# A change to a kernel

A Trainium2 kernel in raw Bass. Each change is traced through the code before it is run; then its result is given, and at the end why.

## The inputs

From the reference program:

~~~python
kernel_name = 'mk_prb_d1_jaxref_r8_7db5b9'
~~~

The reference program's inputs, by name, type and shape:

~~~text
L0_attn_hidden_states: float32 [16, 256, 256]
L0_attn_w_dkv: float32 [128, 256]
L0_attn_w_q: float32 [256, 256]
L0_attn_w_uk: float32 [256, 128]
L0_attn_w_uv: float32 [256, 128]
L0_attn_w_o: float32 [256, 256]
L0_ffn_gate_w: float32 [16, 256]
L0_ffn_expert_gate_up: float32 [16, 352, 256]
L0_ffn_expert_down: float32 [16, 256, 176]
L0_ffn_shared_gate_up: float32 [1408, 256]
L0_ffn_shared_down: float32 [256, 704]
L0_ffn_shared_gate_vec: float32 [1, 256]
~~~

## The kernel

This version passes the check below. Parts that the changes do not touch are left out, as marked.

~~~python
from contextlib import ExitStack
import numpy as np
import concourse.bass as bass
from concourse import mybir
F32 = mybir.dt.float32
F16 = mybir.dt.float16
BF16 = mybir.dt.bfloat16
U32 = mybir.dt.uint32
I32 = mybir.dt.int32
ALU = mybir.AluOpType
ACT = mybir.ActivationFunctionType
AX_X = mybir.AxisListType.X
P = 128
B, S, H = 16, 256, 256
TOK = B * S
HEADS, HD, KV = 16, 16, 128
E, TOPK, I, SI = 16, 4, 176, 704
KC = H // P
GT = 512
NG = TOK // GT
TT = GT // P
BG = GT // S
NF = -(-SI // P)
TILES = TOK // P
SLOT_TILES = (TOK * TOPK + E * (P - 1)) // P
PRE = 1
U = 4
SLOT_TILES = -(-SLOT_TILES // U) * U
NR = E + 1
EPS = 1e-5
NEWTON = 4
LN_STEPS = 4 + 3 * NEWTON
GU = 2 * I
EW = KC * GU + 2 * H
FW = 2 * KC * P + H
W_F = E * EW
W_Q = W_F + NF * FW
W_DKV = W_Q + KC * H
W_UKV = W_DKV + KC * KV
W_O = W_UKV + 2 * H
W_R = W_O + KC * H
RPAD = 32
W_ALL = W_R + KC * RPAD
CH = 2 * FW
SMALL = [(W_ALL - CH, CH), (W_Q, W_ALL - CH - W_Q)]
SHARED = [(c, CH) for c in range(W_F, W_Q, CH)]
assert NF % 2 == 0 and EW <= CH and len(SMALL) == 2 and E == 2 * NG
XS, WS = 16.0, 256.0
XW = XS * WS
QS = 4.0
SC = QS * QS * HD ** 0.5
PS = 1024.0
SLOPE = 0.0625
NEG = -(2.0 ** 100)
UNITS = 12
QT = S // P
BANK_S, BANK_T, BANK_O, BANK_X = (0, 1, 2), (3, 4), 5, (6, 7)
LAG_T, LAG_LO, LAG_V = 2, 3, 4
def unit(u):
    if u < 4:
        return 0, [2 * (4 * (u // 2) + j) + u % 2 for j in range(4)], 1
    u -= 4
    return 1, [2 * (2 * (u // 2) + j) + u % 2 for j in range(2)], 2
def lagged(n, s, lag):
    if isinstance(n, int) and (n * UNITS + s - lag < 0 or n * UNITS + s - lag >= B * UNITS):
        return None
    return (s - lag) % UNITS
def build(nc, x, wall, ident, mask, auxq, auxk, iota, tri, tids, jrow, out):
# ... lines 69 to 71 left out
    xn_d = nc.dram_tensor("xn_d", (TOK, H), F32, kind="Internal").ap()
    xn_v = xn_d.rearrange("(g t p) h -> g p t h", p=P, t=TT)
    base_d = nc.dram_tensor("base_d", (B, P, QT * H), F32, kind="Internal").ap()
    ids_d = nc.dram_tensor("ids_d", (P * SLOT_TILES, 1), I32, kind="Internal").ap()
    y_d = nc.dram_tensor("y_d", (SLOT_TILES * P, H), F32, kind="Internal").ap()
    with ExitStack() as ctx:
        def sb(name, shape, dt=F32):
            return ctx.enter_context(nc.sbuf_tensor(name, shape, dt))
        def sem(name):
            return ctx.enter_context(nc.semaphore(name))
        bank = [ctx.enter_context(nc.psum_tensor(f"bank{i}", [P, 512], F32)) for i in range(8)]
        bank16 = [b[:, :].bitcast(F16) for b in bank]
        whi = sb("whi", [P, W_ALL], F16)
        wlo = sb("wlo", [P, W_ALL], F16)
        xhi = sb("xhi", [P, KC, TOK], F16)
        xlo = sb("xlo", [P, KC, TOK], F16)
# ... lines 88 to 104 left out
        def view(at, shape, dt=F32):
            n = int(np.prod(shape))
            n32 = n if dt in (F32, I32, U32) else n // 2
            v = arena[:, at:at + n32]
            if dt != F32:
                v = v.bitcast(dt)
            names = "abcd"[:len(shape)]
            if len(shape) > 1:
                v = v.rearrange(f"p ({' '.join(names)}) -> p {' '.join(names)}", **dict(zip(names[1:], shape[1:])))
            return v, at + n32
# ... lines 115 to 161 left out
        pthi, a = view(a, [4, 4 * P], F16)
        ptlo, a = view(a, [4, 4 * P], F16)
        onat, a = view(a, [2, QT, H])
        ohi, a = view(a, [KC, S], F16)
        olo, a = view(a, [KC, S], F16)
        hx, a = view(a, [2, 2 * P])
        firsts, b = view(a, [E])
        jr, b = view(b, [SLOT_TILES])
        ge, b = view(b, [SLOT_TILES, E])
        xg, a = view(a, [U, H])
        idc, a = view(a, [U], I32)
        xgh, a = view(a, [2, KC * P], F16)
        xgl, a = view(a, [2, KC * P], F16)
        sg, a = view(a, [2, I])
        hth, a = view(a, [2, 2 * P], F16)
        htl, a = view(a, [2, 2 * P], F16)
        yb, a = view(a, [U, H])
        baser, a = view(0, [TT, H])
        yout, a = view(a, [TT, H])
        yg, a = view(a, [TT, TOPK, H])
        idy, a = view(a, [TT, TOPK], I32)
        sgs, a = view(a, [2, GT])
        hf, a = view(a, [2, GT])
        hhi, a = view(a, [2, GT], F16)
        hlo, a = view(a, [2, GT], F16)
        acc, a = view(a, [TT, 2, H])
        const_in = sem("const_in")
        w_in = [sem(f"w_in{i}") for i in range(2)]
        whi_done = sem("whi_done")
        small_done = sem("small_done")
        wlo_done = sem("wlo_done")
        prep = sem("prep")
        zero_done = sem("zero_done")
        x_in = sem("x_in")
        xs_done = sem("xs_done")
        ln_stat = sem("ln_stat")
        stat_done = sem("stat_done")
        xn_done = sem("xn_done")
        xt_ps = sem("xt_ps")
        xhi_done = sem("xhi_done")
        xlo_done = sem("xlo_done")
        rt_ps = sem("rt_ps")
        lg_done = sem("lg_done")
        rt_step = sem("rt_step")
        top_done = sem("top_done")
        e4_done = sem("e4_done")
        pl_step = sem("pl_step")
        pre_done = sem("pre_done")
        te_step = sem("te_step")
        pos_ps = sem("pos_ps")
        place_done = sem("place_done")
        copy_done = [sem(f"copy_done{i}") for i in range(2)]
        idc_done = sem("idc_done")
        idy_done = sem("idy_done")
        scat = [sem(f"scat{i}") for i in range(2)]
        ids_in = sem("ids_in")
        aux_done = sem("aux_done")
        xres_in = sem("xres_in")
        c_ps = sem("c_ps")
        chi_done = sem("chi_done")
        clo_done = sem("clo_done")
# ... lines 223 to 253 left out
        sg_done = sem("sg_done")
        h_done = sem("h_done")
        th_ps = sem("th_ps")
        hth_done = sem("hth_done")
        htl_done = sem("htl_done")
        y_ps = sem("y_ps")
        y_done = [sem(f"y_done{i}") for i in range(2)]
        ys_done = [sem(f"ys_done{i}") for i in range(U)]
# ... lines 262 to 274 left out
        block = ctx.enter_context(nc.Block())
        def cols(off, n, m):
            return whi[:, off + n * m:off + (n + 1) * m], wlo[:, off + n * m:off + (n + 1) * m]
        def link(eng, sem_, base_, ins, n):
            ins.then_inc(sem_, 1)
            eng.wait_ge(sem_, base_ + n)
        def attention(eng, step, extra, drain):
            def batch(n, half):
                for s in range(UNITS):
                    step(n, s, half, extra)
            for s in range(UNITS):
                extra(-1, s, 1)
            batch(0, 0)
            with eng.Fori(0, (B - 2) // 2) as i:
                batch(2 * i + 1, 1)
                batch(2 * i + 2, 0)
            batch(B - 1, 1)
            for s in range(drain):
                step(B, s, 0, lambda n, s, half: None)
            for s in range(UNITS):
                extra(B, s, 0)
        def expert_rounds(eng, steps):
            last = SLOT_TILES // U
            def take(i, u, k):
                n = i * U + u - k
                r = i if u >= k else i - 1
                if steps[k] is None or (isinstance(i, int) and not 0 <= n < SLOT_TILES):
                    return
                steps[k](*((n, (u - k) % U, r) if k == 3 else (n, (u - k) % U)))
# ... lines 304 to 314 left out
        def _(sp):
            for s, n in ((xs_done, 16), (wlo_done, 2), (o_used, 1), (bs_done, 16),
                         (tx_ps, U), (xgl_done, 2), (h_done, 2), (htl_done, 2), (y_done[0], 1), (y_done[1], 1),
                         *((s, 16) for s in ys_done), (f_done, 2), (d_used, 4), (tok_done, 4), (out_done, 16)):
                sp.sem_inc(s, n)
            sp.dma_start(xin, x_v[0]).then_inc(x_in, 16)
            for dst, src in ((idf[:, :], ident), (maskf[:, :], mask), (iot[:, :], iota), (trif[:, :], tri),
                             (aux[:, 0], auxq), (aux[:, 1], auxk), (tid[:, :], tids), (jr[0:1, :], jrow)):
                sp.dma_start(dst, src).then_inc(const_in, 16)
            for n, (c, m) in enumerate(SMALL):
                sp.dma_start(stage[n][:, 0:m], wall[:, c:c + m]).then_inc(w_in[n], 16)
            sp.wait_ge(small_done, 2)
            def expert_weights(g):
                for u in range(2):
                    sp.wait_ge(wlo_done, 2 * g + u + 1)
                    sp.dma_start(stage[u][:, 0:EW], wall[:, bass.ds((2 * g + u) * EW, EW)]).then_inc(w_in[u], 16)
            with sp.Fori(0, NG - 1) as g:
                expert_weights(g)
# ... lines 333 to 338 left out
            for n, (c, m) in enumerate(SHARED):
                sp.wait_ge(wlo_done, n + 1 + E)
                sp.dma_start(stage[n % 2][:, 0:m], wall[:, c:c + m]).then_inc(w_in[n % 2], 16)
            sp.wait_ge(zero_done, 1)
# ... lines 343 to 347 left out
                sp.wait_ge(base_done, n + 1)
                sp.dma_start(base_d[n].rearrange("p (t h) -> p t h", t=QT), base).then_inc(bs_done, 16)
                sp.dma_start(xres, xb_v[n + 1]).then_inc(xres_in, 16)
            sp.wait_ge(base_done, B)
            sp.dma_start(base_d[B - 1].rearrange("p (t h) -> p t h", t=QT), base).then_inc(bs_done, 16)
            sp.wait_ge(bs_done, 16 * B + 16)
            base_v = base_d.rearrange("(g b) p h -> g p b h", b=BG)
            baser_v = baser.rearrange("p (b t) h -> p b (t h)", b=BG)
            sp.dma_start(baser_v, base_v[0]).then_inc(base_in, 16)
            with sp.Fori(0, SLOT_TILES // U) as i:
                for u in range(U):
                    sp.wait_ge(y_done[u % 2], i * (U // 2) + u // 2 + 2)
                    sp.dma_start(y_d.rearrange("(j p) h -> j p h", p=P)[i * U + u], yb[:, u]).then_inc(ys_done[u], 16)
            with sp.Fori(0, NG - 1) as g:
                sp.wait_ge(d_used, g * TT + 8)
                sp.dma_start(baser_v, base_v[g + 1]).then_inc(base_in, 16)
                sp.wait_ge(tok_done, g * TT + 8)
                sp.dma_start(out_v[g], yout).then_inc(out_done, 16)
            sp.wait_ge(tok_done, NG * TT + 4)
            sp.dma_start(out_v[NG - 1], yout).then_inc(out_done, 16)
            sp.wait_ge(out_done, 16 * NG + 16)
        @block.gpsimd
        def _(pool):
            nc.gpsimd.memset(ids[:, :], 0).then_inc(zero_done, 1)
            def weights_lo(count, u, c, m):
                pool.wait_ge(whi_done, count)
                nc.gpsimd.tensor_tensor(wlo[:, c], stage[u][:, 0:m], whi[:, c], ALU.subtract).then_inc(wlo_done, 1)
            with pool.Fori(0, NG) as g:
                for u in range(2):
                    weights_lo(2 * g + u + 3, u, bass.ds((2 * g + u) * EW, EW), EW)
            for n, (c, m) in enumerate(SHARED):
                weights_lo(n + 3 + E, n % 2, slice(c, c + m), m)
            pool.wait_ge(place_done, 2)
            pool.wait_ge(zero_done, 17)
            def scatter(i):
                for u in range(2):
                    t = 2 * i + (u - 2)
                    if not isinstance(i, int):
                        pool.wait_ge(scat[u], i * 64 - 64)
                    nc.gpsimd.tensor_copy(idp[:, u, 0:TOPK], place[:, bass.ds(t * TOPK, TOPK)])
                    nc.gpsimd.tensor_copy(idp[:, u, TOPK:TOPK + 1], tid[:, bass.ds(t, 1)]).then_inc(copy_done[u], 1)
                    pool.wait_ge(zero_done, 17)
                    pool.wait_ge(copy_done[u], i)
                    for k in range(TOPK):
                        nc.gpsimd.indirect_dma_start(ids_d, bass.IndirectOffsetOnAxis(idp[:, u, k:k + 1], 0),
                                                     idp[:, u, TOPK:TOPK + 1], None).then_inc(scat[u], 16)
            scatter(1)
            with pool.Fori(2, TILES // 2 + 1) as i:
                scatter(i)
            width = E
            while width > 1:
                width //= 2
                pool.wait_ge(te_step, E.bit_length() - width.bit_length())
                nc.gpsimd.tensor_tensor(ge[0:1, :, 0:width], ge[0:1, :, 0:width], ge[0:1, :, width:2 * width],
                                        ALU.add).then_inc(te_step, 1)
            pool.wait_ge(te_step, E.bit_length())
            nc.gpsimd.tensor_scalar(texp[:, :], ge[0:1, :, 0], float(EW), float(-EW), ALU.mult, ALU.add).then_inc(te_step, 1)
            pool.wait_ge(te_step, E.bit_length() + 1)
            for i in range(2):
                pool.wait_ge(scat[i], 64 * TILES // 2)
            nc.gpsimd.dma_start(ids[:, :], ids_d.rearrange("(p j) a -> p (j a)", p=P)).then_inc(ids_in, 16)
            pool.wait_ge(ids_in, 16)
            pool.wait_ge(xs_done, 16 * NG + 16)
            with pool.Fori(0, SLOT_TILES // U) as i:
                for u in range(U):
                    pool.wait_ge(tx_ps, i * U + u + 1)
                    nc.gpsimd.tensor_copy(idc[:, u:u + 1], ids[:, bass.ds(i * U + u, 1)]).then_inc(idc_done, 1)
                    pool.wait_ge(zero_done, 17)
                    pool.wait_ge(idc_done, i * U + u + 1)
                    nc.gpsimd.indirect_dma_start(xg[:, u], None, xn_d,
                                                 bass.IndirectOffsetOnAxis(idc[:, u:u + 1], 0)).then_inc(xg_in[u], 16)
            for u in range(U):
                pool.wait_ge(ys_done[u], 16 * SLOT_TILES // U + 16)
            with pool.Fori(0, NG) as g:
                for t in range(TT):
                    pool.wait_ge(tok_done, g * TT + t + 1)
                    nc.gpsimd.tensor_copy(idy[:, t], slot[:, bass.ds((g * TT + t) * TOPK, TOPK)]).then_inc(idy_done, 1)
                    pool.wait_ge(zero_done, 17)
                    pool.wait_ge(idy_done, g * TT + t + 1)
                    for k in range(TOPK):
                        nc.gpsimd.indirect_dma_start(yg[:, t, k], None, y_d,
                                                     bass.IndirectOffsetOnAxis(idy[:, t, k:k + 1], 0)).then_inc(yg_in[t], 16)
        @block.scalar
        def _(act):
            def weights_hi(count, u, c, m):
                act.wait_ge(w_in[u], count)
                nc.scalar.activation(whi[:, c], stage[u][:, 0:m], ACT.Copy, scale=WS)
                nc.scalar.activation(stage[u][:, 0:m], stage[u][:, 0:m], ACT.Copy, scale=WS).then_inc(whi_done, 1)
            for n, (c, m) in enumerate(SMALL):
                act.wait_ge(w_in[n], 16)
                nc.scalar.activation(whi[:, c:c + m], stage[n][:, 0:m], ACT.Copy, scale=WS).then_inc(whi_done, 1)
            with act.Fori(0, NG) as g:
                for c in range(KC):
                    act.wait_ge(xt_ps, g * KC + c + 1)
                    nc.scalar.activation(xhi[:, c, bass.ds(g * GT, GT)], bank[c][:, :], ACT.Copy, scale=XS)\
                      .then_inc(xhi_done, 1)
                for u in range(2):
                    weights_hi(g * 16 + 32, u, bass.ds((2 * g + u) * EW, EW), EW)
            for n, (c, m) in enumerate(SHARED):
                if n == 1:
                    act.wait_ge(top_done, NG)
                    nc.scalar.activation(e4, d4, ACT.Exp, scale=1.0 / XW)
                    nc.scalar.activation(tz, zs[:, :, 0], ACT.Tanh, scale=0.5 / XW).then_inc(e4_done, 1)
                weights_hi(16 * (2 + NG + n // 2), n % 2, slice(c, c + m), m)
            act.wait_ge(aux_done, 1)
            def exps(n, u):
                qt, heads, nk = unit(u)
                act.wait_ge(bias_done, n * UNITS + u + 1)
                sc = bank[BANK_S[u % 3]][:, :].rearrange("p (h k) -> p h k", k=nk * P)
                pr = prob[:, u % 3].rearrange("p b k -> p (b k)").rearrange("p (h k) -> p h k", k=nk * P)
                for j in range(len(heads)):
                    last = nc.scalar.activation(pr[:, j], sc[:, j], ACT.Exp, bias=nbias[:, u % 3, j:j + 1], scale=1.0 / SC)
                last.then_inc(exp_done, 1)
            def extra(n, s, half):
# ... lines 462 to 464 left out
                if s == 0 and here:
                    act.wait_ge(c_ps, m + 1)
                    nc.scalar.activation(chi, bank[BANK_X[1]][:, 0:S], ACT.Copy, scale=XS / XW).then_inc(chi_done, 1)
                if s == 1 and here:
                    act.wait_ge(q_ps, m + 1)
                    src = bank[BANK_X[0]][:, :].rearrange("p (h a d) -> p h a d", a=1, d=HD)
                    nc.scalar.activation(qs.rearrange("p t h (a d) -> p (t h) a d", a=4)[:, :, 0:3:2],
                                         src.broadcast_to([P, QT * HEADS, 2, HD]), ACT.Copy,
                                         scale=QS / XW).then_inc(qhi_done, 1)
                if s in (3, 4) and here:
                    t = s - 3
# ... lines 476 to 480 left out
                    nc.scalar.activation(vs[:, to * QT + t, :, 0:HD], x_[:, H:2 * H].rearrange("p (h d) -> p h d", d=HD),
                                         ACT.Copy, scale=XS / XW).then_inc(kvhi_done, 1)
                if s in (7, 9) and here:
                    t = (s - 7) // 2
# ... lines 485 to 491 left out
            def step(n, s, half, extra):
                if s:
                    extra(n, s - 1, half)
                if lagged(n, s, LAG_T) is not None:
                    act.wait_ge(pt_ps, n * UNITS + s - LAG_T + 1)
                    nc.scalar.activation(pthi[:, (s - LAG_T) % 4], bank[BANK_T[(s - LAG_T) % 2]][:, :], ACT.Copy,
                                         scale=PS).then_inc(pthi_done, 1)
                if lagged(n, s, 0) is not None:
                    exps(n, s)
            attention(act, step, extra, LAG_T)
            def rows_hi(n, u):
                act.wait_ge(tx_ps, n + 1 + U)
                nc.scalar.activation(xgh[:, u % 2], bank[u % 2][:, 0:2 * P], ACT.Copy, scale=XS).then_inc(xgh_done, 1)
            def silu(n, u):
                act.wait_ge(gu_ps, n + 1)
                nc.scalar.activation(sg[:, u % 2], bank[2 + u % 2][:, 0:I], ACT.Silu, scale=1.0 / XW).then_inc(sg_done, 1)
            def inner_hi(n, u):
                act.wait_ge(th_ps, n + 1)
                nc.scalar.activation(hth[:, u % 2], bank[4 + u % 2][:, 0:2 * P], ACT.Copy).then_inc(hth_done, 1)
            def rows_out(n, u, rounds):
                if u % 2:
                    return
                act.wait_ge(y_ps, n + 1)
                act.wait_ge(ys_done[u], rounds * 16 + 16)
                nc.scalar.activation(yb[:, u], bank[6][:, 0:H], ACT.Copy, scale=1.0 / XW).then_inc(y_done[0], 1)
            steps = (rows_hi, silu, inner_hi, rows_out)
            expert_rounds(act, steps)
# ... lines 519 to 526 left out
        def _(dve):
            V = nc.vector
            def norm(g):
# ... lines 530 to 540 left out
                def step(ins):
                    nonlocal n
                    n += 1
                    link(dve, ln_stat, g * LN_STEPS, ins, n)
# ... lines 545 to 553 left out
                for t in range(TT):
                    V.tensor_scalar(xn[:, t], xin[:, t], mv[:, t, 0:1], rstd[:, t:t + 1],
                                    ALU.subtract, ALU.mult).then_inc(xn_done, 1)
            STEPS = 4
            def top(g):
                dve.wait_ge(rt_ps, g + 1)
                n = 0
                def step(ins):
                    nonlocal n
                    n += 1
                    link(dve, rt_step, g * STEPS, ins, n)
# ... lines 565 to 587 left out
            def rows_turned_lo(g):
                for c in range(KC):
                    dve.wait_ge(xhi_done, g * KC + c + 1)
                    V.scalar_tensor_tensor(xlo[:, c, bass.ds(g * GT, GT)], bank[c][:, :], XS, xhi[:, c, bass.ds(g * GT, GT)],
                                           ALU.mult, ALU.subtract).then_inc(xlo_done, 1)
            norm(0)
            dve.wait_ge(const_in, 16 * 8)
# ... lines 595 to 614 left out
            def step(ins):
                nonlocal done
                done += 1
                link(dve, pl_step, 0, ins, done)
# ... lines 619 to 658 left out
            step(V.tensor_copy(slk, ti))
            V.scalar_tensor_tensor(place[:, :], pf, float(SLOT_TILES), slk, ALU.mult, ALU.add).then_inc(place_done, 1)
            dve.wait_ge(place_done, 1)
            dve.wait_ge(xs_done, 16 * NG + 16)
            dve.wait_ge(wlo_done, 2 + E + len(SHARED))
            V.memset(vs[:, :, :, HD:HD + 1], 1.0)
            V.memset(qs[:, :, :, 48:64], 0.0)
# ... lines 666 to 671 left out
            def tile_out(n, qt, half):
                dve.wait_ge(pv_ps, n * UNITS + (12 if qt else 4))
                o = bank[BANK_O][:, :].rearrange("p (h c) -> p h c", h=HEADS)
                V.reciprocal(rrec[:, qt].rearrange("p (h a) -> p h a", a=1), o[:, :, HD:HD + 1]).then_inc(rrec_done, 1)
                dve.wait_ge(rrec_done, n * QT + qt + 1)
                V.tensor_tensor(onat[:, half, qt].rearrange("p (h d) -> p h d", d=HD), o[:, :, 0:HD],
                                rrec[:, qt].rearrange("p (h a) -> p h a", a=1).broadcast_to([P, HEADS, HD]),
                                ALU.mult).then_inc(o_used, 1)
            def row_max(n, u):
                qt, heads, nk = unit(u)
                dve.wait_ge(s_ps, n * UNITS + u + 1)
                V.tensor_reduce(nmax[:, u % 3, 0:len(heads)],
                                bank[BANK_S[u % 3]][:, :].rearrange("p (h k) -> p h k", k=nk * P),
                                AX_X, ALU.max, negate=True).then_inc(max_done, 1)
            def bias(n, u):
                heads = unit(u)[1]
                dve.wait_ge(max_done, n * UNITS + u + 1)
                V.tensor_scalar(nbias[:, u % 3, 0:len(heads)], nmax[:, u % 3, 0:len(heads)], 1.0 / SC, None,
                                ALU.mult).then_inc(bias_done, 1)
            def extra(n, s, half):
                m = n + 1
# ... lines 693 to 695 left out
                if s == 0 and here:
                    dve.wait_ge(chi_done, m + 1)
                    V.scalar_tensor_tensor(clo, bank[BANK_X[1]][:, 0:S], XS / XW, chi, ALU.mult, ALU.subtract)\
                     .then_inc(clo_done, 1)
                if s == 1 and here:
                    dve.wait_ge(qhi_done, m + 1)
                    qv = qs.rearrange("p t h d -> p (t h) d")
                    V.scalar_tensor_tensor(qv[:, :, HD:2 * HD], bank[BANK_X[0]][:, :].rearrange("p (h d) -> p h d", d=HD),
                                           QS / XW, qv[:, :, 0:HD], ALU.mult, ALU.subtract).then_inc(qlo_done, 1)
                if s in (3, 4) and here:
                    t = s - 3
                    x_ = bank[BANK_X[1 - t]]
                    dve.wait_ge(kvhi_done, m * QT + t + 1)
                    V.scalar_tensor_tensor(ks[:, t, :, 2 * HD:3 * HD], x_[:, 0:H].rearrange("p (h d) -> p h d", d=HD),
                                           QS / XW, ks[:, t, :, 0:HD], ALU.mult, ALU.subtract)
                    v = vs[:, to * QT + t]
                    V.scalar_tensor_tensor(v[:, :, HD + 2:2 * HD + 2], x_[:, H:2 * H].rearrange("p (h d) -> p h d", d=HD),
                                           XS / XW, v[:, :, 0:HD], ALU.mult, ALU.subtract).then_inc(kvlo_done, 1)
                if s in (6, 10) and here:
                    t = (s - 6) // 4
# ... lines 716 to 718 left out
                if s == 5 and before:
                    dve.wait_ge(ohi_done, n)
                    V.scalar_tensor_tensor(olo.rearrange("p c q -> p (c q)"), bank[BANK_X[1]][:, :], 1.0,
                                           ohi.rearrange("p c q -> p (c q)"), ALU.mult, ALU.subtract).then_inc(olo_done, 1)
                if s == 8 and before:
                    dve.wait_ge(xres_in, n * 16)
                    dve.wait_ge(bs_done, n * 16)
                    dve.wait_ge(wo_ps, n)
                    V.scalar_tensor_tensor(base.rearrange("p t h -> p (t h)"), bank[BANK_X[0]][:, :], 1.0 / XW,
                                           xres.rearrange("p t h -> p (t h)"), ALU.mult, ALU.add).then_inc(base_done, 1)
            def step(n, s, half, extra):
                if lagged(n, s, 0) is not None:
                    row_max(n, s)
                if s in (7, 11):
                    extra(n, s - 1, half)
                if lagged(n, s, 0) is not None:
                    bias(n, s)
                if lagged(n, s, LAG_LO) is not None:
                    dve.wait_ge(pthi_done, n * UNITS + s - LAG_LO + 1)
                    V.scalar_tensor_tensor(ptlo[:, (s - LAG_LO) % 4], bank[BANK_T[(s - LAG_LO) % 2]][:, :], PS,
                                           pthi[:, (s - LAG_LO) % 4], ALU.mult, ALU.subtract).then_inc(ptlo_done, 1)
                v = lagged(n, s, LAG_V)
                if v == 3:
                    tile_out(n, 0, half)
                if v == 11:
                    tile_out(n - 1, 1, 1 - half)
                if s and s not in (7, 11):
                    extra(n, s - 1, half)
            V.tensor_tensor(ge[0:1], jr[0:1, :].rearrange("p (j a) -> p j a", a=1).broadcast_to([1, SLOT_TILES, E]),
                            firsts[0:1].rearrange("p (a e) -> p a e", a=1).broadcast_to([1, SLOT_TILES, E]),
                            ALU.is_ge).then_inc(te_step, 1)
            attention(dve, step, extra, LAG_V)
            def rows_lo(n, u):
                dve.wait_ge(xgh_done, n + 1)
                V.scalar_tensor_tensor(xgl[:, u % 2], bank[u % 2][:, 0:2 * P], XS, xgh[:, u % 2], ALU.mult,
                                       ALU.subtract).then_inc(xgl_done, 1)
            def inner(n, u):
                dve.wait_ge(sg_done, n + 1)
                V.scalar_tensor_tensor(hx[:, u % 2, 0:I], bank[2 + u % 2][:, I:2 * I], XS / XW, sg[:, u % 2],
                                       ALU.mult, ALU.mult).then_inc(h_done, 1)
            def inner_lo(n, u):
                dve.wait_ge(hth_done, n + 1)
                V.scalar_tensor_tensor(htl[:, u % 2], bank[4 + u % 2][:, 0:2 * P], 1.0, hth[:, u % 2], ALU.mult,
                                       ALU.subtract).then_inc(htl_done, 1)
            def rows_out(n, u, rounds):
                if u % 2 == 0:
                    return
                dve.wait_ge(y_ps, n + 1)
                dve.wait_ge(ys_done[u], rounds * 16 + 16)
                V.tensor_scalar(yb[:, u], bank[7][:, 0:H], 1.0 / XW, None, ALU.mult).then_inc(y_done[1], 1)
            expert_rounds(dve, (rows_lo, inner, inner_lo, rows_out))
            def shared_inner(g, f):
                dve.wait_ge(silu_done, g * NF + f + 1)
                dve.wait_ge(u_ps, g * NF + f + 1)
                V.scalar_tensor_tensor(hf[:, f % 2], bank[2 * (f % 2) + 1][:, :], XS / XW, sgs[:, f % 2],
                                       ALU.mult, ALU.mult).then_inc(f_done, 1)
                dve.wait_ge(fhi_done, g * NF + f + 1)
                V.tensor_tensor(hlo[:, f % 2], hf[:, f % 2], hhi[:, f % 2], ALU.subtract).then_inc(flo_done, 1)
            def shared_out(g):
                dve.wait_ge(base_in, g * 16 + 16)
                dve.wait_ge(d_ps, g * NF + NF)
                for t in range(TT):
                    V.scalar_tensor_tensor(acc[:, t, 0], bank[4 + t // 2][:, (t % 2) * H:(t % 2 + 1) * H],
                                           sgate[:, bass.ds(g * TT + t, 1)], baser[:, t], ALU.mult,
                                           ALU.add).then_inc(d_used, 1)
            def expert_sum(g, t):
                tk = g * TT + t
                if t == 0:
                    dve.wait_ge(out_done, g * 16 + 16)
                dve.wait_ge(yg_in[t], g * 64 + 64)
                dve.wait_ge(d_used, tk + 5)
                for k in range(TOPK):
                    if k:
                        dve.wait_ge(acc_done, (TOPK - 1) * tk + k)
                    dst = yout[:, t] if k == TOPK - 1 else acc[:, t, (k + 1) % 2]
                    ins = V.scalar_tensor_tensor(dst, yg[:, t, k], cw4[:, bass.ds(tk, 1), k].rearrange("p a -> p a"),
                                                 acc[:, t, k % 2], ALU.mult, ALU.add)
                    ins.then_inc(tok_done if k == TOPK - 1 else acc_done, 1)
            for f in range(NF):
# ... lines 798 to 808 left out
        def _(pe):
            mm = nc.tensor.matmul
            def three(dst, pairs, start=True, stop=True, **more):
                n = 0
                for (lh, ll), (rh, rl) in pairs:
                    for a, b in ((lh, rh), (lh, rl), (ll, rh)):
                        last = mm(dst, a, b, start=start and n == 0, stop=stop and n == 3 * len(pairs) - 1, **more)
                        n += 1
                return last
            pe.wait_ge(prep, 1)
            pe.wait_ge(small_done, 2)
            with pe.Fori(0, NG) as g:
# ... lines 821 to 827 left out
                for t in range(TT):
                    ts = bass.ds(g * GT + t * P, P)
                    last = three(bank[2][:, t * RPAD:t * RPAD + NR],
                                 [((xhi[:, k, ts], xlo[:, k, ts]), [w[:, 0:NR] for w in cols(W_R, k, RPAD)]) for k in range(KC)])
                last.then_inc(rt_ps, 1)
            pe.wait_ge(pre_done, 1)
            mm(bank[0][:, :], onesh[:, :], pre[:, PRE, 0:TILES * E], start=True, stop=False)
            mm(bank[0][:, :], trih[:, :], msk.rearrange("p t e -> p (t e)"), start=False, stop=True)
            mm(bank[1][:, 0:E], onesh[:, :], pre[:, PRE, TILES * E:], start=True, stop=True).then_inc(pos_ps, 1)
            pe.wait_ge(aux_done, 1)
            def scores(n, u, half):
                qt, heads, nk = unit(u)
                dst = bank[BANK_S[u % 3]][:, :].rearrange("p (h k) -> p h k", k=nk * P)
                if u == 0:
                    pe.wait_ge(qT_done, n * QT + QT)
# ... lines 843 to 846 left out
                for j, h in enumerate(heads):
                    r = 64 * (h % 2)
                    last = mm(dst[:, j], qT[r:r + 64, h // 2, b0 + qt * P:b0 + (qt + 1) * P],
                              kT[r:r + 64, h // 2, b0:b0 + nk * P],
                              start=j == 0, stop=False, skip_group_check=True)
                last = mm(dst[:, :, (nk - 1) * P:nk * P], idb[:, :],
                          maskb[:, :].rearrange("p (a k) -> p a k", a=1).broadcast_to([P, len(heads), P]),
                          start=False, stop=True, skip_group_check=True)
                last.then_inc(s_ps, 1)
            def transpose_probs(n, s):
                m = s - LAG_T
                pe.wait_ge(exp_done, n * UNITS + m + 1)
                if not isinstance(n, int) or n * UNITS + m >= 2:
                    pe.wait_ge(ptlo_done, n * UNITS + m - 1)
                for i in range(4):
                    last = nc.tensor.transpose(bank[BANK_T[m % 2]][:, i * P:(i + 1) * P], prob[:, m % 3, i], idf[:, :])
                last.then_inc(pt_ps, 1)
            def values(n, s, u, half):
# ... lines 865 to 869 left out
                for j, h in enumerate(heads):
                    for k in range(nk):
                        v = vs[:, half * QT + k, h]
                        hi, lo = (w[:, u % 4, (j * nk + k) * P:(j * nk + k + 1) * P] for w in (pthi, ptlo))
                        mm(o[:, h, 0:HD + 1], hi, v[:, 0:HD + 1], start=k == 0, stop=False, skip_group_check=True)
                        mm(o[:, h, 0:HD], hi, v[:, HD + 2:2 * HD + 2], start=False, stop=False, skip_group_check=True)
                        last = mm(o[:, h, 0:HD + 1], lo, v[:, 0:HD + 1], start=False, stop=k == nk - 1,
                                  skip_group_check=True)
                last.then_inc(pv_ps, 1)
            def extra(n, s, half):
# ... lines 880 to 882 left out
                if s == 0 and here:
                    ts = bass.ds(m * S, S)
                    three(bank[BANK_X[1]][:, 0:S],
                          [(cols(W_DKV, k, KV), (xhi[:, k, ts], xlo[:, k, ts])) for k in range(KC)]).then_inc(c_ps, 1)
                if s == 1 and here:
                    for t in range(QT):
                        ts = bass.ds(m * S + t * P, P)
                        last = three(bank[BANK_X[0]][:, t * H:(t + 1) * H],
                                     [((xhi[:, k, ts], xlo[:, k, ts]), cols(W_Q, k, H)) for k in range(KC)])
                    last.then_inc(q_ps, 1)
                if s in (3, 4) and here:
# ... lines 894 to 897 left out
                    ts = slice(t * P, (t + 1) * P)
                    three(bank[BANK_X[1 - t]][:, :], [((chi[:, ts], clo[:, ts]), cols(W_UKV, 0, 2 * H))]).then_inc(kv_ps, 1)
                if s in (7, 9) and here:
                    t = (s - 7) // 2
# ... lines 902 to 921 left out
                if s == 5 and before:
                    pe.wait_ge(o_used, n * QT + 1)
                    if here:
                        pe.wait_ge(kvlo_done, m * QT + 1)
                    for c in range(KC):
                        for t in range(QT):
                            last = nc.tensor.transpose(bank[BANK_X[1]][:, (c * QT + t) * P:(c * QT + t + 1) * P],
                                                       onat[:, 1 - half, t, c * P:(c + 1) * P], idf[:, :])
                    last.then_inc(oT_ps, 1)
                if s == 8 and before:
                    pe.wait_ge(olo_done, n)
                    if here:
                        pe.wait_ge(kT_done, m * QT + 1)
                    for t in range(QT):
                        ts = slice(t * P, (t + 1) * P)
                        last = three(bank[BANK_X[0]][:, t * H:(t + 1) * H],
                                     [((ohi[:, k, ts], olo[:, k, ts]), cols(W_O, k, H)) for k in range(KC)])
                    last.then_inc(wo_ps, 1)
            def step(n, s, half, extra):
                if lagged(n, s, 0) is not None:
                    scores(n, s, half)
                if lagged(n, s, LAG_T) is not None:
                    transpose_probs(n, s)
                v = lagged(n, s, LAG_V)
                if v is not None:
                    values(n, s, v, half if s >= LAG_V else 1 - half)
                extra(n, s, half)
            attention(pe, step, extra, LAG_V)
            pe.wait_ge(wlo_done, 2 + E + len(SHARED))
            pe.wait_ge(base_done, B)
            pe.wait_ge(te_step, E.bit_length() + 1)
            offs = [pe.alloc_register(f"expert_columns{u}") for u in range(U)]
            def expert(n, u):
                pe.reg_load(offs[u], texp[0:1, bass.ds(n, 1)])
            def columns_of(u):
                return pe.snap(offs[u], min_val=0, max_val=(E - 1) * EW)
            def rows(n, u, rounds):
                pe.wait_ge(xg_in[u], rounds * 16 + 16)
                pe.wait_ge(xgl_done, n + 1)
                for c in range(KC):
                    last = nc.tensor.transpose(bank[u % 2][:, c * P:(c + 1) * P], xg[:, u, c * P:(c + 1) * P], idf[:, :])
                last.then_inc(tx_ps, 1)
            def gate_up(n, u):
                off = columns_of(u)
                pe.wait_ge(xgl_done, n + 3)
                pe.wait_ge(h_done, n + 1)
                three(bank[2 + u % 2][:, 0:GU],
                      [((xgh[:, u % 2, c * P:(c + 1) * P], xgl[:, u % 2, c * P:(c + 1) * P]),
                        [w[:, bass.ds(off + c * GU, GU)] for w in (whi, wlo)]) for c in range(KC)]).then_inc(gu_ps, 1)
            def turn(n, u):
                pe.wait_ge(h_done, n + 3)
                pe.wait_ge(htl_done, n + 1)
                for c in range(2):
                    last = nc.tensor.transpose(bank[4 + u % 2][:, c * P:(c + 1) * P], hx[:, u % 2, c * P:(c + 1) * P], idf[:, :])
                last.then_inc(th_ps, 1)
            def down(n, u, rounds):
                off = columns_of(u)
                pe.wait_ge(htl_done, n + 3)
                pe.wait_ge(y_done[u % 2], rounds * 2 + u // 2 + 1)
                three(bank[6 + u % 2][:, 0:H],
                      [((hth[:, u % 2, c * P:(c + 1) * P], htl[:, u % 2, c * P:(c + 1) * P]),
                        [w[:, bass.ds(off + KC * GU + c * H, H)] for w in (whi, wlo)]) for c in range(2)]).then_inc(y_ps, 1)
            last_round = SLOT_TILES // U
            def take(i, u):
                for k, stepk in enumerate((rows, gate_up, turn, down)):
                    n = i * U + u - k
                    if k == 2 and not (isinstance(i, int) and i * U + u >= SLOT_TILES):
                        expert(i * U + u, u)
                    if isinstance(i, int) and not 0 <= n < SLOT_TILES:
                        continue
                    r = i if u >= k else i - 1
                    if k in (0, 3):
                        stepk(n, (u - k) % U, r)
                    else:
                        stepk(n, (u - k) % U)
            for u in range(U):
                take(0, u)
            with pe.Fori(1, last_round) as i:
                for u in range(U):
                    take(i, u)
            for u in range(3):
                take(last_round, u)
            with pe.Fori(0, NG) as g:
                gs = bass.ds(g * GT, GT)
                for f in range(NF + 1):
                    if f < NF:
                        n = g * NF + f
                        off = W_F + f * FW
                        pe.wait_ge(f_done, n + 1)
                        three(bank[2 * (f % 2)][:, :], [(cols(off, k, P), (xhi[:, k, gs], xlo[:, k, gs])) for k in range(KC)])\
                            .then_inc(g_ps, 1)
                        three(bank[2 * (f % 2) + 1][:, :],
                              [(cols(off, KC + k, P), (xhi[:, k, gs], xlo[:, k, gs])) for k in range(KC)]).then_inc(u_ps, 1)
                    if f:
                        pe.wait_ge(flo_done, g * NF + f)
                        if f == 1:
                            pe.wait_ge(d_used, g * TT + 4)
                        o = W_F + (f - 1) * FW + 2 * KC * P
                        for t in range(TT):
                            ts = slice(t * P, (t + 1) * P)
                            last = three(bank[4 + t // 2][:, (t % 2) * H:(t % 2 + 1) * H],
                                         [((hhi[:, (f - 1) % 2, ts], hlo[:, (f - 1) % 2, ts]), (whi[:, o:o + H], wlo[:, o:o + H]))],
                                         start=f == 1 and t % 2 == 0, stop=f == NF, skip_group_check=True)
                        last.then_inc(d_ps, 1)
def weight_columns(w_dkv, w_q, w_uk, w_uv, w_o, gate_w, gate_up, down, shared_gate_up, shared_down, shared_vec):
    f32 = np.float32
    pad = np.zeros((NF * P - SI, H), f32)
    out = np.zeros((P, W_ALL), f32)
    for e in range(E):
        dst = out[:, e * EW:(e + 1) * EW]
        dst[:, :KC * GU] = gate_up[e].T.reshape(KC, P, GU).transpose(1, 0, 2).reshape(P, KC * GU)
        dst[:, KC * GU:KC * GU + H] = down[e].T[:P]
        dst[:I - P, KC * GU + H:] = down[e].T[P:]
    gate = np.concatenate([shared_gate_up[:SI], pad])
    up = np.concatenate([shared_gate_up[SI:], pad])
    dn = np.concatenate([shared_down.T, pad])
    gu = np.stack([gate.reshape(NF, P, KC, P), up.reshape(NF, P, KC, P)], 1).transpose(4, 0, 1, 3, 2).reshape(P, NF, 2 * KC * P)
    out[:, W_F:W_Q] = np.concatenate([gu, dn.reshape(NF, P, H).transpose(1, 0, 2)], 2).reshape(P, W_Q - W_F)
    def chunked(w, n):
        return w.T.reshape(-1, P, n).transpose(1, 0, 2).reshape(P, -1)
    out[:, W_Q:W_DKV] = chunked(w_q, H)
    out[:, W_DKV:W_UKV] = chunked(w_dkv, KV)
    out[:, W_UKV:W_O] = np.concatenate([w_uk.T, w_uv.T], 1)
    out[:, W_O:W_R] = chunked(w_o, H)
    r = np.zeros((RPAD, H), f32)
    r[:E], r[E:NR] = gate_w, shared_vec
    out[:, W_R:] = chunked(r, RPAD)
    return out
def constants():
    f32 = np.float32
    p = np.arange(P)
    ident = np.eye(P, dtype=f32)
    mask = np.where(p[None, :] > p[:, None], NEG, 0).astype(f32)
    auxq, auxk = np.zeros((P, 2, 16), f32), np.zeros((P, 2, 16), f32)
    pos = p[:, None] + P * np.arange(2)[None, :]
    auxq[:, :, 0], auxq[:, :, 1] = 1, -SC * SLOPE * pos
    auxk[:, :, 0], auxk[:, :, 1] = SC * SLOPE * pos, 1
    iota = np.tile(np.arange(E, dtype=f32), (P, 1))
    tri = (p[:, None] < p[None, :]).astype(f32)
    tids = (p[:, None] + P * np.arange(TILES)[None, :]).astype(np.int32)
    jrow = np.arange(SLOT_TILES, dtype=f32)[None, :]
    return ident, mask, auxq, auxk, iota, tri, tids, jrow
def kernel(**inputs):
    import concourse.bacc as _bacc
# ... lines 1066 to 1072 left out
    arrays = {"x": np.ascontiguousarray(a["L0_attn_hidden_states"].reshape(TOK, H)), "wall": wall, "ident": ident,
              "mask": mask, "auxq": auxq, "auxk": auxk, "iota": iota, "tri": tri,
              "tids": tids, "jrow": jrow}
    nc = _bacc.Bacc("TRN2", target_bir_lowering=False, num_devices=1)
    args = [nc.dram_tensor(f"in_{n}", v.shape, mybir.dt.from_np(v.dtype), kind="ExternalInput").ap()
            for n, v in arrays.items()]
    out = nc.dram_tensor("out", (TOK, H), F32, kind="ExternalOutput").ap()
# ... lines 1080 to 1083 left out
~~~

## The check

Each version is built for the chip and then run in the instruction-level simulator with its race detector on. The run must end, and the outputs must be finite and agree with the reference within bounds. A version can fail by a data race, a semaphore race, a deadlock, NaN or inf, wrong values, a read of memory that it has not written, or a refusal by the build. The simulator fills memory that was never written with NaN and refuses most reads of bytes that still belong to an earlier tile.

## Change 1, to the kernel above

~~~diff
--- before.py
+++ after.py
@@ -32,6 +32,8 @@
 LN_STEPS = 4 + 3 * NEWTON
 GU = 2 * I
 EW = KC * GU + 2 * H
+HALF = P // 2
+assert P < I <= P + HALF
 FW = 2 * KC * P + H
 W_F = E * EW
 W_Q = W_F + NF * FW
@@ -189,6 +191,7 @@
         w_in = [sem(f"w_in{i}") for i in range(2)]
         whi_done = sem("whi_done")
         small_done = sem("small_done")
+        pair_done = sem("pair_done")
         wlo_done = sem("wlo_done")
         prep = sem("prep")
         zero_done = sem("zero_done")
@@ -375,6 +378,10 @@
             with pool.Fori(0, NG) as g:
                 for u in range(2):
                     weights_lo(2 * g + u + 3, u, bass.ds((2 * g + u) * EW, EW), EW)
+                    pool.wait_ge(wlo_done, 2 * g + u + 3)
+                    c = bass.ds((2 * g + u) * EW + EW - H, H)
+                    nc.gpsimd.tensor_copy(whi[HALF:, c], wlo[HALF:, c]).then_inc(pair_done, 1)
+                    pool.wait_ge(pair_done, 2 * g + u + 1)
             for n, (c, m) in enumerate(SHARED):
                 weights_lo(n + 3 + E, n % 2, slice(c, c + m), m)
             pool.wait_ge(place_done, 2)
@@ -755,7 +762,9 @@
             def inner(n, u):
                 dve.wait_ge(sg_done, n + 1)
                 V.scalar_tensor_tensor(hx[:, u % 2, 0:I], bank[2 + u % 2][:, I:2 * I], XS / XW, sg[:, u % 2],
-                                       ALU.mult, ALU.mult).then_inc(h_done, 1)
+                                       ALU.mult, ALU.mult)
+                V.scalar_tensor_tensor(hx[:, u % 2, P + HALF:I + HALF], bank[2 + u % 2][:, I + P:2 * I], XS / XW,
+                                       sg[:, u % 2, P:I], ALU.mult, ALU.mult).then_inc(h_done, 1)
             def inner_lo(n, u):
                 dve.wait_ge(hth_done, n + 1)
                 V.scalar_tensor_tensor(htl[:, u % 2], bank[4 + u % 2][:, 0:2 * P], 1.0, hth[:, u % 2], ALU.mult,
@@ -949,6 +958,7 @@
             attention(pe, step, extra, LAG_V)
             pe.wait_ge(wlo_done, 2 + E + len(SHARED))
             pe.wait_ge(base_done, B)
+            pe.wait_ge(pair_done, E)
             pe.wait_ge(te_step, E.bit_length() + 1)
             offs = [pe.alloc_register(f"expert_columns{u}") for u in range(U)]
             def expert(n, u):
@@ -978,9 +988,12 @@
                 off = columns_of(u)
                 pe.wait_ge(htl_done, n + 3)
                 pe.wait_ge(y_done[u % 2], rounds * 2 + u // 2 + 1)
-                three(bank[6 + u % 2][:, 0:H],
-                      [((hth[:, u % 2, c * P:(c + 1) * P], htl[:, u % 2, c * P:(c + 1) * P]),
-                        [w[:, bass.ds(off + KC * GU + c * H, H)] for w in (whi, wlo)]) for c in range(2)]).then_inc(y_ps, 1)
+                y = bank[6 + u % 2][:, 0:H]
+                three(y, [((hth[:, u % 2, 0:P], htl[:, u % 2, 0:P]),
+                           [w[:, bass.ds(off + KC * GU, H)] for w in (whi, wlo)])], stop=False)
+                c = off + KC * GU + H
+                mm(y, hth[:, u % 2, P:2 * P], whi[:, bass.ds(c, H)], start=False, stop=False)
+                mm(y, htl[0:I - P, u % 2, P:2 * P], whi[0:I - P, bass.ds(c, H)], start=False, stop=True).then_inc(y_ps, 1)
             last_round = SLOT_TILES // U
             def take(i, u):
                 for k, stepk in enumerate((rows, gate_up, turn, down)):
@@ -1032,6 +1045,7 @@
         dst[:, :KC * GU] = gate_up[e].T.reshape(KC, P, GU).transpose(1, 0, 2).reshape(P, KC * GU)
         dst[:, KC * GU:KC * GU + H] = down[e].T[:P]
         dst[:I - P, KC * GU + H:] = down[e].T[P:]
+        dst[HALF:HALF + I - P, KC * GU + H:] = down[e].T[P:]
     gate = np.concatenate([shared_gate_up[:SI], pad])
     up = np.concatenate([shared_gate_up[SI:], pad])
     dn = np.concatenate([shared_down.T, pad])
~~~

### Trace

1. The hunks.
 - Constants: `HALF = P // 2` = 64, with `assert P < I <= P + HALF`, that is 128 < 176 <= 192.
 - New semaphore `pair_done`.
 - Pool weight loop: a wait on `wlo_done`, a `tensor_copy` from `wlo[64:128]` into `whi[64:128]` over the last H = 256 columns of one expert, an increment of `pair_done` and a wait on it.
 - DVE `inner`: the `h_done` increment moves from the first write of `hx[..., 0:176]` to a new write of `hx[..., 192:240]`.
 - PE preamble: a wait for `pair_done` at 16.
 - PE `down`: six matmuls become three for chunk 0, one full-K matmul for chunk 1 and one matmul with K = 48, in bank 6 or 7.
 - Host: rows 64:112 of each expert's last 256 columns repeat `down[e].T[128:176]`.

2. Host layout. KC = 2, GU = 352, so EW = 704 + 512 = 1216. The destination `dst[HALF:HALF + I - P, KC * GU + H:]` is rows 64..111 and columns 960..1215, shape 48 x 256, and `down[e].T[P:]` is 48 x 256. Rows 48..63 and 112..127 keep the zeros of `np.zeros((P, W_ALL), f32)`. The shapes agree.

3. Do the columns copied by the pool match? `c = bass.ds((2 * g + u) * EW + EW - H, H)` starts at offset 960 within the expert. In `down`, `c = off + KC * GU + H` is off + 704 + 256 = off + 960. They match. The largest offset is 15·1216 + 960 + 256 = 16·1216 = W_F, so nothing runs into the shared weights.

4. Does the copy read a finished `wlo`? SP preloads `wlo_done` with 2 through `(wlo_done, 2)`. Each `weights_lo` adds 1. For g=0,u=0 the new wait is 3, which is 2 + 1. For g=3,u=1 it is 10, which is 2 + 8. For g=7,u=1 it is 18, which is 2 + 16. Each value needs the very increment of the `tensor_tensor` just issued. The PE wait `2 + E + len(SHARED)` agrees that only the preload and these pool steps make up the total. The wait also covers the Trainium skill's warning that consecutive Pool instructions are not a barrier between the Q7 cores.

5. Who else touches those `whi` bytes? ACT writes them in `weights_hi` and then increments `whi_done` on its following instruction; `weights_lo` waits `2 * g + u + 3`, the two small pieces plus this expert. The pool's own `tensor_tensor` reads all rows of `whi` before the overwrite, and step 4 closes that hazard. ACT meanwhile may write the next expert's columns, which are disjoint. No printed attention or router matmul uses expert columns; those go through `cols` with W_Q, W_DKV, W_UKV, W_O and W_R. The expert reads by PE come after `pe.wait_ge(pair_done, E)`.

6. Could the new waits block anything? `pair_done` starts at 0; after the first copy it is 1 and the wait is `2*0+0+1` = 1; after the last it is 16. Both increments come from instructions issued ahead of their waits, with no need for another engine. SP's `wlo_done` waits for refilling `stage` are still fed by the same increments, and `stage` is not touched by the copy. PE waits for 16, and the pool loop does not depend on that later PE point. No cycle arises.

7. Is the copy legal? Both operands are SBUF fp16, start at partition 64 and cover 64 partitions with 256 columns. GpSimd stays out of PSUM here. Cores 4..7 each move their own partitions.

8. `inner`. Target `hx[:, u % 2, 192:240]` is 48 wide; `bank[2 + u % 2][:, 304:352]` is 48 wide; `sg[:, u % 2, 128:176]` is 48 wide. The source is the up half starting at I = 176, index 128 on, so it repeats `hx` columns 128..175. One PSUM input and one SBUF input is allowed on the vector engine. The two writes are disjoint (0..175 and 192..239), so no write-after-write exists between them.

9. Does `h_done` on the second instruction cover the first? The Trainium skill calls the vector queue strict FIFO and says the next op does not start until the pipe empties, except where it is not held. Here start partitions are all 0, so the overlap question stays: could the second finish before the first? Both are streams through one in-order 8-stage datapath, so the later cannot drain its writes ahead of the earlier. The printed pair `ks` then `vs` with a single `kvlo_done` relies on the same order. The order stands.

10. Reuse of `hx`, `sg` and bank 2/3. `gate_up(n)` waits `h_done` at n + 1 = 2 + (n − 1), so `inner(n − 2)` with both its reads is done before the bank is refilled. `silu(n)` follows `gu_ps`, thus `sg` is free too. `turn(n − 2)` is issued by PE in slot n, `gate_up(n)` in slot n + 1; matmuls complete in program order, so `inner(n)` through `sg_done` follows the earlier transposes of the same `hx` half.

11. Are `hx` columns 176..191 and 240..255 written? The initialising line is not among those visible. The earlier `turn` already transposed `hx[:, u % 2, 128:256]` and `inner_hi` reads the whole result from the bank, so all of 176..255 had to be finite. Are they zero? Rows 48..63 and 112..127 meet zero weights in `whi` (the copied `wlo` there is 0 − 0), so any finite value contributes nothing. Rows 64..111 are freshly written for every n before `turn` waits `h_done` at n + 3. An initial fill lies before the first `turn`; if it came after the first `inner`, columns 192..239 would suffer, but that would need a fill in the middle of the expert rounds, which no visible line shows.

12. Arithmetic of `down`. After the transpose, `hth[:, u%2, 128:256]` holds hi in rows 0..47 and the same hi in rows 64..111. `whi` holds whi in rows 0..47 and wlo in rows 64..111. One matmul gives hi·whi + hi·wlo. The next, `htl[0:48]` with `whi[0:48]`, gives lo·whi; restricting it to 48 rows keeps out the lo·wlo rows. These are the same three products as before, without a dropped or doubled term. Scale is unchanged.

13. Accumulation flags. `three(y, ..., stop=False)` has `start` true only on its first matmul and `stop` false throughout; then two matmuls with `start=False`, the last with `stop=True`. One group is open in the bank at a time, and the last carries `y_ps`.

14. K = 48 into the same bank as K = 128: could two row tiles collide? The skill warns of different row tiles writing one bank at once. The 48-row matmul starts at partition 0 and its rows are also used by the preceding full-height matmul, so they are not disjoint row tiles that run side by side. Both operands start at partition 0. `scores` follows 64-row matmuls with a full one in one bank in the same manner.

15. Readiness of `hth` and `htl`: `pe.wait_ge(htl_done, n + 3)` is unchanged and `htl` follows `hth_done`. Bank 6/7 reuse still waits `y_done`.

16. Weighing. No fault follows from the visible lines. The riskiest new access is the in-place overwrite of `whi[64:128]`, closed by the pool's `wlo_done` wait on one side and `pe.wait_ge(pair_done, E)` on the other. Residual doubt rests on the unseen fill of `hx` and on builder acceptance of the 48-row operand. The forecast is that it passes.

Verdict before the run: it passes the check (chance of passing: 88 in 100).

### Result

The version passed the check.

## Why change 1 passed

A near version failed with a data race:

~~~text
RaceCondition: Serialization hazard (Pool instruction with Q7 core 0 reading SBUF partitions 64-79 then Pool instruction with Q7 core 4 reading SBUF partitions 64-79): the earlier instruction is Pool instruction #8 and engine Pool is only synchronized with Pool instructions through #7 when the current instruction issues; two Q7 cores both reading, or both writing, the same 16 SBUF partitions at the same time can corrupt data and hang the Pool engine (seen on trn2 hardware). Make the Pool engine wait for the earlier instruction's completion before it issues the current one.
Earlier instruction:
[cut]
~~~

From that version to this one:

~~~diff
--- before.py
+++ after.py
@@ -382,4 +382,5 @@
                     c = bass.ds((2 * g + u) * EW + EW - H, H)
                     nc.gpsimd.tensor_copy(whi[HALF:, c], wlo[HALF:, c]).then_inc(pair_done, 1)
+                    pool.wait_ge(pair_done, 2 * g + u + 1)
             for n, (c, m) in enumerate(SHARED):
                 weights_lo(n + 3 + E, n % 2, slice(c, c + m), m)
~~~

The risky place is the pool's weight loop. With `HALF` = 64, `tensor_copy(whi[HALF:, c], wlo[HALF:, c])` starts at partition 64. Q7 cores are counted from the operand's start partition, so core 0 handles 64-79 in the copy, while core 4 handles them in the full-height `tensor_tensor` of `weights_lo`. Consecutive Pool instructions do not hold the cores together, as the Trainium skill states.

Two waits keep the copy apart from its neighbours. Before it, `pool.wait_ge(wlo_done, 2 * g + u + 3)` needs the subtraction just issued: 2 preloaded, plus 2g + u + 1. After it, `pool.wait_ge(pair_done, 2 * g + u + 1)` needs that copy itself, from 1 to 16.

The near version lacked only the second wait. Its message names core 0, then core 4, both reading 64-79: likely the copy, then the next `weights_lo`. That call waits on `whi_done`, raised by the scalar engine, which says nothing about the copy's completion. Disjoint columns do not help; the message's rule concerns two cores on the same 16 partitions. In the kernel before the change, successive `weights_lo` instructions all start at partition 0, so each partition stays with one core.

On a chip. No chip run of this version is shown, and a pass in the simulator leaves that open.

The trace in hindsight. The forecast was right, but the wait that decided the case was checked in step 6 only for deadlock, and step 16 left it out of the closing lines. Step 4 did close the hazard before the copy. Step 7 is false: "Cores 4..7 each move their own partitions"; counted from start partition 64, cores 0 to 3 move them. That error hid the core clash with the next `weights_lo`. The recounted semaphore values and column offsets hold. Step 11 rested on an unseen fill of `hx`; the pass settles for the simulator that no unwritten or NaN value got through there, and also the builder's acceptance of the 48-row operand that step 16 doubted.

To carry over. When a Pool compute instruction starting at a nonzero partition is put between full-height ones, count the Q7 cores from each operand's start partition and check for a completion wait on both sides, even where the columns are disjoint.
